# A change to a kernel

A Trainium2 kernel in raw Bass. Each change is traced through the code before it is run; then its result is given, and at the end why.

## The kernel

This version passes the check below. Parts that the changes do not touch are left out, as marked.

~~~python
from contextlib import ExitStack
import concourse.bass as bass
from concourse import mybir
F32 = mybir.dt.float32
I32 = mybir.dt.int32
BF16 = mybir.dt.bfloat16
ALU = mybir.AluOpType
ACT = mybir.ActivationFunctionType
P = 128
D = 128
TILES = 4
G = P * TILES
EPS = 1e-5
# ... lines 14 to 16 left out
SRC, DSTC, SCAT, PAY, LAST, FIRST, DINV, WROW = 0, 4, 8, 12, 20, 24, 28, 32
REC = 36
PEN_B, KEEP_B, KEEP_F, W_F = 0, 1, 2, 3
WEIGHTS = ["W0", "Wq", "Wk", "We", "Wv", "M1S", "M1D", "M2", "U1X", "U1A", "U2", "G1", "G2"]
VECTORS = ["b0", "mb1", "mb2", "c1", "c2", "bq", "bk", "be", "bv", "gb1", "gamma", "beta", "gb2"]
class Step:
    def __init__(self, j, unroll, off):
        self.j, self.unroll, self.off = j, unroll, off
        self.fixed = isinstance(j, int)
    def lin(self, mult=1, add=0, div=1):
        return self.j * (mult * (self.unroll // div)) + (mult * (self.off // div) + add)
    def slot(self, count=2):
        return self.off % count
def wait(eng, sem, value):
    if isinstance(value, int) and value <= 0:
        return
    eng.wait_ge(sem, value)
def uses(count, k, ring):
    return (count + ring - 1 - k) // ring
def run_groups(eng, count, unroll, stages, first=0):
    deepest = max(lag for lag, _ in stages)
    first = max(first, -(-(deepest + 4) // unroll))
    last = (count - 1) // unroll
    def at(j, u):
        for lag, work in stages:
            step = Step(j, unroll, u - lag)
            if step.fixed and not 0 <= step.lin() < count:
                continue
            work(step)
    for t in range(first * unroll):
        at(t // unroll, t % unroll)
    with eng.Fori(first, last) as j:
        for u in range(unroll):
# ... lines 50 to 55 stand in the diff
        self.counts = []
        self.passed = self.sem("passed")
    def hold(self, eng, sem, value):
        if isinstance(value, int):
            wait(eng, sem, value)
            return
        eng.wait_ge(sem, value)
        eng.sem_inc(self.passed, 1)
    def sb(self, name, shape, dt=F32):
        return self.ctx.enter_context(self.nc.sbuf_tensor(f"{self.name}_{name}", shape, dt))
    def two(self, name, shape, dt=F32, count=2):
        return [self.sb(f"{name}{i}", shape, dt) for i in range(count)]
    def bank(self, name):
        return self.ctx.enter_context(self.nc.psum_tensor(f"{self.name}_bank_{name}", [P, G], F32))
    def sem(self, name):
        self.counts.append(self.ctx.enter_context(self.nc.semaphore(f"{self.name}_{name}")))
        return self.counts[-1]
    def sem2(self, name, count=2):
        return [self.sem(f"{name}{i}") for i in range(count)]
    def swdge2(self, name, count=2):
        return [self.nc.alloc_semaphore(f"{self.name}_{name}{i}") for i in range(count)]
    def block(self):
        self.ctx.callback(self.clear)
        return self.ctx.enter_context(self.nc.Block())
    def clear(self):
        numbers = sorted(sem.num for sem in self.counts)
        start = 0
        for i, number in enumerate(numbers):
            if i + 1 == len(numbers) or numbers[i + 1] != number + 1:
                self.nc.gpsimd.sem_clear(range(numbers[start], number + 1))
                start = i + 1
        self.nc.all_engine_barrier()
def tile(buf, c):
    return buf[:, c * D:(c + 1) * D]
def tiles3(buf):
    return buf[:, :].rearrange("p (c d) -> p c d", c=TILES)
def cols_of(table, g, width):
    return table[:, bass.ds(g * width, width)]
def flat(along, g, what):
    return along[bass.ds(g, 1), what, :].rearrange("a g -> (a g)").partition_broadcast(P)
def edge_rows(table, g, base=0):
    return table[bass.ds(g * G + base, G), :].rearrange("(c p) d -> p c d", p=P)
# ... lines 98 to 107 stand in the diff
    def stats(self, v, s, rows, ready=None):
        k = s.slot(4)
        if ready is not None:
            v.wait_ge(ready, s.lin(1, 1))
        for c in range(TILES):
            ins = v.bn_stats(self.st[k][:, 6 * c:6 * c + 6], tile(rows, c))
        ins.then_inc(self.st_done, 1)
    def moments(self, v, s):
        k = s.slot(4)
        v.wait_ge(self.st_done, s.lin(1, 1))
        v.sem_inc(self.settled, 1)
        for c in range(TILES):
            ins = v.bn_aggr(self.mv[k][:, 2 * c:2 * c + 2], self.st[k][:, 6 * c:6 * c + 6])
        ins.then_inc(self.mv_done, 1)
    def root(self, a, s):
        k = s.slot(4)
        a.wait_ge(self.mv_done, s.lin(1, 1))
        a.activation(self.sd[k][:, :], self.mv[k][:, 1::2], ACT.Sqrt, bias=self.eps).then_inc(self.sd_done, 1)
    def invert(self, v, s):
        k = s.slot(4)
        v.wait_ge(self.sd_done, s.lin(1, 1))
        v.reciprocal(self.rs[k][:, :], self.sd[k][:, :]).then_inc(self.rs_done, 1)
    def masked(self, v, s, mask):
        k = s.slot(4)
        v.wait_ge(self.rs_done, s.lin(1, 1))
        v.tensor_tensor(self.rm[k][:, :], self.rs[k][:, :], mask, ALU.mult).then_inc(self.rm_done, 1)
# ... lines 134 to 138 left out
    def scale(self, v, s, rows, out, out_done, masked=False):
        k = s.slot(4)
        v.wait_ge(self.rm_done if masked else self.rs_done, s.lin(1, 1))
        factor = self.rm[k] if masked else self.rs[k]
        for c in range(TILES):
            ins = v.tensor_scalar(tile(out, c), tile(rows, c), self.mv[k][:, 2 * c:2 * c + 1],
                                  factor[:, c:c + 1], ALU.subtract, ALU.mult)
        ins.then_inc(out_done, 1)
    def scale_a(self, a, s, rows, out, out_done):
        k = s.slot(4)
        a.wait_ge(self.rm_done, s.lin(1, 1))
        for c in range(TILES):
            ins = a.activation(tile(out, c), tile(rows, c), ACT.Identity, bias=self.rm[k][:, c:c + 1],
                               scale=self.rs[k][:, c:c + 1])
        ins.then_inc(out_done, 1)
class Weights:
    def __init__(self, room):
# ... lines 156 to 161 left out
        self.ident = room.sb("ident", [P, P])
# ... lines 163 to 165 left out
        self.eps = room.sb("eps", [P, 1])
# ... lines 167 to 182 left out
    def t(self, i):
        return self.turned[:, i * D:(i + 1) * D]
# ... lines 185 to 187 left out
    def row(self, name):
        i = VECTORS.index(name)
        return self.rows[:, i * D:(i + 1) * D]
def prepare_weights(nc, w, mats_in, vec_cols, vec_rows, wrow_in):
    with ExitStack() as ctx:
        room = Room(nc, ctx, "prep")
# ... lines 194 to 201 left out
        rest = room.sb("rest", [P, D])
        part = room.sb("part", [P, D], BF16)
# ... lines 204 to 211 left out
        block = room.block()
        @block.sync
        def _(sp):
            sp.dma_start(w.mats[:, :], mats_in).then_inc(loaded, 16)
            sp.dma_start(w.cols[:, :], vec_cols).then_inc(loaded, 16)
            sp.dma_start(w.rows[:, :], vec_rows.rearrange("k d -> (k d)").partition_broadcast(P)).then_inc(loaded, 16)
            sp.dma_start(w.wcol[:, :], wrow_in).then_inc(loaded, 16)
# ... lines 219 to 291 left out
            def split(row, parts):
                keep(v.memset(parts[:, :], 0.0))
                keep(v.tensor_copy(rest[:, :], row))
                for i in range(3):
                    keep(v.tensor_copy(part[:, :], rest[:, :]))
                    at = slice(32 * i, 32 * i + 1)
                    keep(v.tensor_copy(parts[at, :], part[at, :]))
                    keep(v.tensor_tensor(rest[:, :], rest[:, :], part[:, :], ALU.subtract))
# ... lines 300 to 302 left out
def prepare_edges(nc, w, ng, nodes, ints_in, ew_in, along, facts, slots):
    with ExitStack() as ctx:
        room = Room(nc, ctx, "edges")
# ... lines 306 to 308 left out
        al = room.sb("along", [ng, 4, G])
# ... lines 310 to 313 left out
        rec = room.sb("rec", [P, ng, REC], I32)
# ... lines 315 to 325 left out
        block = room.block()
        @block.sync
        def _(sp):
# ... lines 329 to 332 left out
            sp.dma_start(slots.rearrange("(a b) c -> a b c", a=125), iota_id[:, :, :]).then_inc(stored, 16)
            sp.wait_ge(alongs, 1)
            sp.dma_start(along, al[:, :, :]).then_inc(stored, 16)
            sp.wait_ge(rec_ok, 1)
            sp.dma_start(facts, rec[:, :, :]).then_inc(stored, 16)
            sp.wait_ge(stored, 48)
        @block.gpsimd
        def _(pool):
            nc.gpsimd.iota(iota_id[:, :, 1], pattern=[[1, nodes // 125]], base=0,
                           channel_multiplier=nodes // 125).then_inc(ids, 1)
            nc.gpsimd.memset(iota_id[:, :, 0], NO_ROW).then_inc(ids, 1)
            nc.gpsimd.iota(f["pos"][:, :], pattern=[[1, G]], base=0, channel_multiplier=G,
                           allow_small_or_imprecise_dtypes=True).then_inc(posed, 1)
            nc.gpsimd.iota(rec[:, :, PAY:PAY + 2 * TILES:2], pattern=[[G, ng], [P, TILES]], base=0,
                           channel_multiplier=1).then_inc(posed, 1)
# ... lines 348 to 364 left out
            keep(v.tensor_scalar(f["first"][:, :], al[:, KEEP_F, :], -1.0, 1.0, ALU.mult, ALU.add))
# ... lines 366 to 407 left out
        def _(a):
            a.wait_ge(ready, 1)
            a.activation(f["begin"][:, :], f["deg"][:, :], ACT.Sqrt).then_inc(rooted, 1)
        @block.tensor
        def _(pe):
# ... lines 413 to 417 left out
            for k in range(2):
                ins = pe.transpose(ps_e[0:ng, 256 + k:257 + k], crow[:, k, 0:ng], w.ident[0:1, 0:1])
            ins.then_inc(col_back, 1)
            pe.wait_ge(ready, 2)
            for i, (k, at) in enumerate(TURN):
                for c in range(TILES):
                    pe.transpose(ps[i][:, c * ng:(c + 1) * ng], f[k][:, c * P:(c + 1) * P], w.ident[0:ng, 0:ng])
            for c in range(TILES):
# ... lines 426 to 433 stand in the diff
        xin, u, z, x2, x3b, z4, o = (room.two(k, [P, G], count=4) for k in "xin u z x2 x3b z4 o".split())
        x1T, rT, x3T, hT, hsq = (room.two(k, [P, G]) for k in "x1T rT x3T hT hsq".split())
        junk2 = room.sb("junk2", [P, G])
        junk4 = room.sb("junk4", [P, G])
        st = room.two("st", [P, 6 * TILES])
        mv = room.two("mv", [P, 2 * TILES])
        sd23, hst = (room.two(k, [P, 2 * TILES]) for k in "sd23 hst".split())
        rs23 = room.two("rs23", [P, 2 * TILES], count=4)
        rs4 = room.two("rs4", [P, TILES], count=4)
        sd1, rs1, sq2, hm2, hvar, sdh, rsh, sq4, sd4 = (
            room.two(k, [P, TILES]) for k in "sd1 rs1 sq2 hm2 hvar sdh rsh sq4 sd4".split())
        rec = room.two("rec", [P, REC], I32)
        got = room.two("got", [P, 2 * TILES], I32)
        ps_t1, ps_t3, ps_u, ps_w, ps_z, ps_h = (room.bank(k) for k in ("t1", "t3", "u", "w", "z", "h"))
# ... lines 448 to 453 stand in the diff
        def rows(table, s):
            at = min(s.lin(G), nodes - G) if s.fixed else s.lin(G)
            return table[bass.ds(at, G), :].rearrange("(p c) d -> p (c d)", c=TILES)
        def each_tile(factors):
            return factors.unsqueeze(2).broadcast_to([P, TILES, D])
        block = room.block()
        @block.sync
        def _(sp):
            def load(s):
                k = s.slot(4)
                room.hold(sp, done["u"], s.lin(1, -3))
                sp.dma_start(xin[k][:, :], rows(x, s)).then_inc(x_in[k], 16)
            def store(s, table, buf, written, landed):
                k = s.slot(4)
                if s.fixed and s.lin() == count - 1:
# ... lines 469 to 476 stand in the diff
        @block.vector
        def _(v):
            def stats1(s):
                k = s.slot()
                v.wait_ge(done["y"], s.lin(1, 1))
                for c in range(TILES):
                    ins = v.bn_stats(st[k][:, 6 * c:6 * c + 6], tile(xin[s.slot(4)], c))
                ins.then_inc(done["st"], 1)
            def moments1(s):
                k = s.slot()
                v.wait_ge(done["st"], s.lin(1, 1))
# ... lines 488 to 490 left out
                ins.then_inc(done["mv"], 1)
            def invert1(s):
# ... lines 493 to 495 left out
            def scale1(s):
# ... lines 497 to 502 left out
            def add_mlp(s):
                k4 = s.slot(4)
                v.wait_ge(done["zp"], s.lin(1, 1))
                wait(v, done["x2"], s.lin(1, -3))
                v.tensor_tensor(z[k4][:, :], ps_z[:, :], u[k4][:, :], ALU.add).then_inc(done["z"], 1)
            def invert23(s):
                k = s.slot()
                v.wait_ge(done["sd23"], s.lin(1, 1))
                wait(v, done["x2"], s.lin(1, -3))
                v.reciprocal(rs23[s.slot(4)][:, :], sd23[k][:, :]).then_inc(done["rs23"], 1)
            def scale3(s):
# ... lines 514 to 520 left out
            def moments_h(s):
# ... lines 522 to 524 left out
            def square_h(s):
# ... lines 526 to 528 left out
            def var_h(s):
# ... lines 530 to 532 left out
            def clamp_h(s):
# ... lines 534 to 536 left out
            def invert_h(s):
# ... lines 538 to 540 left out
            def add_gcn(s):
# ... lines 542 to 544 left out
                for c in range(TILES):
                    ins = v.scalar_tensor_tensor(out=tile(z4[k4], c), in0=tile(ps_p[k], c), scalar=rsh[k][:, c:c + 1],
                                                 in1=tile(x3b[k4], c), op0=ALU.mult, op1=ALU.add)
                ins.then_inc(done["z4"], 1)
            def invert4(s):
                k = s.slot()
# ... lines 551 to 559 stand in the diff
                k = s.slot()
                a.wait_ge(done["mv"], s.lin(1, 1))
                a.activation(sd1[k][:, :], mv[k][:, 1::2], ACT.Sqrt, bias=w.eps[:, :]).then_inc(done["sd1"], 1)
            def mlp_in(s):
                k = s.slot()
                a.wait_ge(done["t1"], s.lin(1, 1))
                a.copy(x1T[k][:, :], ps_t1[:, :]).then_inc(done["x1T"], 1)
            def mlp_mid(s):
# ... lines 568 to 570 left out
            def squares2(s):
# ... lines 572 to 576 left out
            def root23(s):
# ... lines 578 to 580 left out
                a.activation(sd23[k][:, TILES:2 * TILES], sq2[k][:, :], ACT.Sqrt, bias=w.eps2[:, :],
                             scale=(1.0 + EPS) / D).then_inc(done["sd23"], 1)
            def gcn_in(s):
                k = s.slot()
                a.wait_ge(done["t3"], s.lin(1, 1))
                a.activation(x3T[k][:, :], ps_t3[:, :], ACT.Identity, bias=w.neggb2[:, :]).then_inc(done["x3T"], 1)
            def gcn_mid(s):
# ... lines 588 to 590 left out
                a.activation(hT[k][:, :], ps_w[:, :], ACT.Relu, bias=w.col("gb1")).then_inc(done["hT"], 1)
            def square_h(s):
                k = s.slot()
                a.wait_ge(done["hT"], s.lin(1, 1))
                a.activation(hsq[k][:, :], hT[k][:, :], ACT.Square).then_inc(done["hsq"], 1)
            def root_h(s):
                k = s.slot()
                a.wait_ge(done["hvar"], s.lin(1, 1))
                a.activation(sdh[k][:, :], hvar[k][:, :], ACT.Sqrt, bias=w.eps[:, :]).then_inc(done["sdh"], 1)
            def squares4(s):
                k, k4 = s.slot(), s.slot(4)
                a.wait_ge(done["z4"], s.lin(1, 1))
                for c in range(TILES):
                    ins = a.activation(tile(junk4, c), tile(z4[k4], c), ACT.Square, accum_out=sq4[k][:, c:c + 1])
                ins.then_inc(done["sq4"], 1)
            def root4(s):
# ... lines 607 to 619 stand in the diff
            def mlp1(s):
                k = s.slot()
                pe.wait_ge(done["x1T"], s.lin(1, 1))
                wait(pe, done["rT"], s.lin())
                pe.matmul(ps_u[:, :], w.u1c[:, :], x1T[k][:, :], start=True, stop=True).then_inc(done["ua"], 1)
            def mlp2(s):
# ... lines 626 to 628 left out
                for c in range(TILES):
                    pe.matmul(tile(ps_z, c), w.ones16[:, :], w.c2s[:, :], start=True, stop=False)
                    ins = pe.matmul(tile(ps_z, c), tile(rT[k], c), w.u2c[:, :], start=False, stop=True)
                ins.then_inc(done["zp"], 1)
# ... lines 633 to 638 stand in the diff
            def gcn1(s):
                k = s.slot()
                pe.wait_ge(done["x3T"], s.lin(1, 1))
                wait(pe, done["hT"], s.lin())
                pe.matmul(ps_w[:, :], w.g1c[:, :], x3T[k][:, :], start=True, stop=True).then_inc(done["wa"], 1)
            def gcn2(s):
                k = s.slot()
                pe.wait_ge(done["hT"], s.lin(1, 1))
                wait(pe, done["z4"], s.lin(1, -1))
                for c in range(TILES):
                    pe.matmul(tile(ps_p[k], c), tile(hT[k], c), w.g2c[:, :], start=True, stop=True)
                wait(pe, done["hst"], s.lin())
                for c in range(TILES):
                    pe.matmul(ps_h[:, TILES + c:TILES + c + 1], tile(hT[k], c), w.mean_col[:, :], start=True, stop=True)
                pe.wait_ge(done["hsq"], s.lin(1, 1))
# ... lines 654 to 660 stand in the diff
            def add_b0(s):
                k4 = s.slot(4)
                pool.wait_ge(x_in[k4], s.lin(16, 16, div=4))
                pool.tensor_tensor(tiles3(xin[k4]), tiles3(xin[k4]), over_tiles(w.row("b0")), ALU.add).then_inc(done["y"], 1)
            def scale2(s):
                k4 = s.slot(4)
                pool.wait_ge(done["rs23"], s.lin(1, 1))
                wait(pool, x2_out[k4], s.lin(16, 0, div=4))
                pool.tensor_tensor(tiles3(x2[k4]), tiles3(z[k4]), each_tile(rs23[k4][:, 0:TILES]), ALU.mult).then_inc(done["x2"], 1)
            def scale4(s):
                k4 = s.slot(4)
                pool.wait_ge(done["rs4"], s.lin(1, 1))
# ... lines 673 to 678 stand in the diff
                pool.dma_start(rec[k][:, :], cols_of(facts, s.lin(), REC)).then_inc(rec_in[k], 16)
            def put_slots(s):
                k = s.slot()
                room.hold(pool, rec_in[k], s.lin(16, 16, div=2))
                for c in range(TILES):
                    pool.indirect_dma_start(slots, bass.IndirectOffsetOnAxis(rec[k][:, SCAT + c:SCAT + c + 1], 0),
                                            rec[k][:, PAY + 2 * c:PAY + 2 * c + 2], None, bounds_check=top,
                                            oob_is_err=False).then_inc(put[k], 16)
            def find_load(s):
                k = s.slot()
                room.hold(pool, found[k], s.lin(16 * TILES, 0, div=2))
                pool.dma_start(rec[k][:, :], cols_of(facts, s.lin(), REC)).then_inc(rec_in[k], 16)
            def find_slots(s):
# ... lines 692 to 694 left out
                for c in range(TILES):
                    pool.indirect_dma_start(got[k][:, 2 * c:2 * c + 2], None, slots,
                                            bass.IndirectOffsetOnAxis(rec[k][:, SRC + c:SRC + c + 1], 0),
                                            bounds_check=top, oob_is_err=False).then_inc(found[k], 16)
            def keep_slots(s):
                k = s.slot()
                room.hold(pool, found[k], s.lin(16 * TILES, 16 * TILES, div=2))
                pool.dma_start(cols_of(mapped, s.lin(), 2 * TILES),
                               got[k][:, :]).then_inc(kept[k], 16)
            def paced(base, groups, loops, stages):
                def dense_time(t):
# ... lines 706 to 711 stand in the diff
                            dense_time(2 * s.lin() + part + base)
# ... lines 713 to 718 stand in the diff
                    dense_time(t)
            paced(0, half, ng, [(1, put_slots), (0, put_load)])
            for k in range(2):
                pool.wait_ge(put[k], 16 * TILES * uses(ng, k, 2))
# ... lines 723 to 838 stand in the diff
        room = Room(nc, ctx, "max")
        mask = room.two("mask", [P, TILES], I32, count=4)
        mi = room.two("mi", [P, 2 * TILES], I32, count=4)
        flags = room.two("flags", [P, 2, G], count=4)
        wr = room.two("wr", [P, G], count=4)
        xs, xd, xdT, ag, x2 = (room.two(k, [P, G], count=4) for k in "xs xd xdT ag x2".split())
        xsT, pre, hT, rT, zT = (room.two(k, [P, G]) for k in "xsT pre hT rT zT".split())
        ps_d, ps_s, ps_h, ps_m, ps_r, ps_u = (room.bank(k) for k in "dshmru")
        ps_z = [room.bank("z0"), room.bank("z1")]
        nz = Norm(room, "nz", w.eps[:, :])
        done = {k: room.sem(k + "_done") for k in "turnd turns xsT spread ha pre hT ma max ra rT ua zT turnz x2".split()}
        mask_in, mi_in, flags_in, wr_in, xd_in, xs_in, x2_out = (
            room.sem2(k, 4) for k in ("mask_in", "mi_in", "flags_in", "wr_in", "xd_in", "xs_in", "x2_out"))
        over_in = room.swdge2("over_in", 4)
        block = room.block()
# ... lines 854 to 856 left out
        def _(sp):
            def load(s):
# ... lines 859 to 861 left out
                sp.dma_start(mi[k][:, :], cols_of(mapped, g, 2 * TILES)).then_inc(mi_in[k], 16)
                sp.dma_start(tiles3(xs[k]), edge_rows(s1, g)).then_inc(xs_in[k], 16)
                room.hold(sp, done["turnd"], s.lin(1, -3))
                sp.dma_start(tiles3(xd[k]), edge_rows(t1, g)).then_inc(xd_in[k], 16)
                room.hold(sp, done["pre"], s.lin(1, -3))
                sp.dma_start(wr[k][:, :], flat(along, g, W_F)).then_inc(wr_in[k], 16)
# ... lines 868 to 870 left out
            def load_mask(s):
                k = s.slot(4)
                room.hold(sp, done["x2"], s.lin(1, -3))
                at = group(s) * REC + FIRST
                sp.dma_start(mask[k][:, :], facts[:, bass.ds(at, TILES)]).then_inc(mask_in[k], 16)
            def store(s):
                k = s.slot(4)
                room.hold(sp, done["x2"], s.lin(1, 1))
                sp.dma_start(edge_rows(t2, group(s), nodes), tiles3(x2[k])).then_inc(x2_out[k], 16)
            run_groups(sp, ng, 4, [(0, load), (4, load_mask), (8, store)])
            for k in range(4):
                sp.wait_ge(x2_out[k], 16 * uses(ng, k, 4))
        @block.gpsimd
        def _(pool):
            top = pool.to_reg(rows_all - 1)
            def overlay(s):
# ... lines 887 to 889 left out
                for c in range(TILES):
                    pool.indirect_dma_start(tile(xs[k], c), None, t1,
                                            bass.IndirectOffsetOnAxis(mi[k][:, 2 * c:2 * c + 1], 0),
                                            bounds_check=top, oob_is_err=False).then_inc(over_in[k], 16)
            run_groups(pool, ng, 4, [(0, overlay)])
        @block.tensor
        def _(pe):
# ... lines 897 to 915 left out
            def message(s):
                k = s.slot()
                pe.wait_ge(done["hT"], s.lin(1, 1))
                wait(pe, done["max"], s.lin())
                pe.matmul(ps_m[:, :], w.mat("M2"), hT[k][:, :], start=True, stop=True).then_inc(done["ma"], 1)
# ... lines 921 to 1003 left out
        room = Room(nc, ctx, "att")
        rec = room.two("rec", [P, REC], I32, count=4)
        mi = room.two("mi", [P, 2 * TILES], I32, count=4)
        keep, keep2, ea, xs, xd, xsT, xdT, x3, x3n, x3s, sc, pr = (
            room.two(k, [P, G], count=4) for k in "keep keep2 ea xs xd xsT xdT x3 x3n x3s sc pr".split())
# ... lines 1009 to 1011 left out
        ns = Norm(room, "ns", w.eps[:, :])
        done = {k: room.sem(k + "_done") for k in
                ("turnd turns turne xsT eT spread qa q eva ev ka qk qke sca sc pr va m sum zT turnz x3 x3n x3s").split()}
        keep2_in = room.sem2("keep2_in", 4)
        rec_in, mi_in, keep_in, ea_in, xd_in, x3_out, x3n_out, x3s_out = (
            room.sem2(k, 4) for k in ("rec_in", "mi_in", "keep_in", "ea_in", "xd_in", "x3_out", "x3n_out", "x3s_out"))
        xs_in = room.swdge2("xs_in", 4)
        block = room.block()
# ... lines 1020 to 1038 left out
            def store(s):
                k = s.slot(4)
                g = s.lin()
                room.hold(sp, done["x3s"], s.lin(1, 1))
                sp.dma_start(edge_rows(s3, g), tiles3(x3s[k])).then_inc(x3s_out[k], 16)
            def store_dst(s):
                k = s.slot(4)
                g = s.lin()
                room.hold(sp, done["x3"], s.lin(1, 1))
                sp.dma_start(edge_rows(d3, g), tiles3(x3[k])).then_inc(x3_out[k], 16)
                room.hold(sp, done["x3n"], s.lin(1, 1))
                sp.dma_start(edge_rows(t3, g), tiles3(x3n[k])).then_inc(x3n_out[k], 16)
# ... lines 1051 to 1057 left out
            def gather(s):
                k = s.slot(4)
                room.hold(pool, done["turns"], s.lin(1, -3))
                room.hold(pool, done["x3s"], s.lin(1, -3))
                room.hold(pool, mi_in[k], s.lin(16, 16, div=4))
                for c in range(TILES):
                    pool.indirect_dma_start(tile(xs[k], c), None, t2,
                                            bass.IndirectOffsetOnAxis(mi[k][:, 2 * c + 1:2 * c + 2], 0),
                                            bounds_check=top, oob_is_err=False).then_inc(xs_in[k], 16)
# ... lines 1067 to 1081 left out
            def turn(s, buf, bank, arrived, per, freed, over):
                k = s.slot(4)
                pe.wait_ge(arrived[k], s.lin(per, per, div=4))
                wait(pe, freed, s.lin())
                for c in range(TILES):
                    ins = pe.transpose(tile(bank, c), tile(buf[k], c), w.ident[:, :])
                ins.then_inc(over, 1)
# ... lines 1089 to 1167 left out
            def dst_out(s):
                k = s.slot(4)
                wait(v, x3_out[k], s.lin(16, 0, div=4))
                wait(v, done["x3n"], s.lin(1, -3))
                nz.scale(v, s, ps_z, x3[k], done["x3"], masked=True)
# ... lines 1173 to 1197 left out
            def src_out(s):
                k = s.slot(4)
                wait(a, x3s_out[k], s.lin(16, 0, div=4))
                a.wait_ge(xs_in[k], s.lin(64, 64, div=4))
                ns.scale_a(a, s, xs[k], x3s[k], done["x3s"])
# ... lines 1203 to 1224 left out
def gcn_layer(nc, w, ng, nodes, facts, along, mapped, own_t, src_t, last, next_t=None, next_s=None, d3=None, out=None):
    with ExitStack() as ctx:
        room = Room(nc, ctx, "gcn2" if last else "gcn1")
        rec = room.two("rec", [P, REC], I32, count=4)
        mi = room.two("mi", [P, 2 * TILES], I32, count=4)
        flags = room.two("flags", [P, 2, G], count=4)
        xs, xd, o_d = (room.two(k, [P, G], count=4) for k in "xs xd o_d".split())
# ... lines 1232 to 1239 left out
        nd = Norm(room, "nd", w.eps[:, :])
        ns = None if last else Norm(room, "ns", w.eps[:, :])
        weight = w.mat("G2") if last else w.mat("G1")
        bias = w.row("gb2") if last else w.row("gb1")
        done = {k: room.sem(k + "_done") for k in
                "turns turnd xsT ws sum sT pd psr cd rd hd hg hb od rs hs sg os".split()}
        rec_in, mi_in, flags_in, xd_in, xs_in, x3_in, os_out = (
            room.sem2(k, 4) for k in ("rec_in", "mi_in", "flags_in", "xd_in", "xs_in", "x3_in", "os_out"))
        over_in = room.swdge2("over_in", 4)
        od_out = room.swdge2("od_out", 4) if last else room.sem2("od_out", 4)
        block = room.block()
# ... lines 1251 to 1272 left out
            def store(s):
                k = s.slot(4)
                g = s.lin()
                room.hold(sp, done["os"], s.lin(1, 1))
                sp.dma_start(edge_rows(next_s, g), tiles3(o_s[k])).then_inc(os_out[k], 16)
                room.hold(sp, done["od"], s.lin(1, 1))
                sp.dma_start(edge_rows(next_t, g), tiles3(o_d[k])).then_inc(od_out[k], 16)
# ... lines 1280 to 1356 left out
        def _(v):
# ... lines 1358 to 1362 left out
            def sum_up(s):
# ... lines 1364 to 1367 left out
                first = s.fixed and s.lin() == 0
# ... lines 1369 to 1376 left out
            def dst_bias(s):
                k, k4 = s.slot(), s.slot(4)
                dinv = rec[k4][:, DINV:DINV + TILES].bitcast(F32)
                v.wait_ge(rec_in[k4], s.lin(16, 16, div=4))
# ... lines 1381 to 1388 left out
            def dst_gamma(s):
# ... lines 1390 to 1392 left out
                v.tensor_tensor(tiles3(g_d[k]), tiles3(h_d[k]), over_tiles(w.row("gamma")), ALU.mult).then_inc(done["hg"], 1)
            def dst_beta(s):
                k = s.slot()
                v.wait_ge(done["hg"], s.lin(1, 1))
                v.tensor_tensor(tiles3(g_d[k]), tiles3(g_d[k]), over_tiles(w.row("beta")), ALU.add).then_inc(done["hb"], 1)
            def src_beta(s):
# ... lines 1399 to 1401 left out
                v.tensor_tensor(tiles3(o_s[k4]), tiles3(g_s[k4]), over_tiles(w.row("beta")), ALU.add).then_inc(done["os"], 1)
            def add_x3(s):
# ... lines 1404 to 1406 left out
                v.tensor_tensor(r_d[k][:, :], c_d[k][:, :], x3[k4][:, :], ALU.add).then_inc(done["rd"], 1)
# ... lines 1408 to 1423 left out
        def _(a):
# ... lines 1425 to 1435 left out
            def src_relu(s):
# ... lines 1437 to 1439 left out
                a.activation(r_s[k][:, :], ps_ps[k][:, :], ACT.Relu).then_inc(done["rs"], 1)
# ... lines 1441 to 1456 left out
def build(nc, x, ints, ew, edge_attr, mats, cols, rows, wrow, out):
    nodes = x.shape[0]
    ng = ew.shape[0]
    def table(name, shape, dt=F32):
        return nc.dram_tensor(name, shape, dt).ap()
    facts = table("facts", [P, ng * REC], I32)
    along = table("along", [ng, 4, G])
    slots = table("slots", [nodes, 2], I32)
    mapped = table("mapped", [P, ng * 2 * TILES], I32)
    t1, s1 = table("t1", [ng * G, D]), table("s1", [ng * G, D])
    t2 = table("t2", [nodes + ng * G, D])
    t3, s3, d3 = table("t3", [ng * G, D]), table("s3", [ng * G, D]), table("d3", [ng * G, D])
    th, sh = table("th", [ng * G, D]), table("sh", [ng * G, D])
    with ExitStack() as ctx:
# ... lines 1471 to 1478 stand in the diff
        gcn_layer(nc, w, ng, nodes, facts, along, mapped, th, sh, True, d3=d3, out=out)
def kernel(**inputs):
    import numpy as np
    import concourse.bacc as bacc
    from concourse.bass_utils import run_bass_kernel_spmd as run
    a = {k: np.ascontiguousarray(v) for k, v in inputs.items()}
    nodes, d = a["x"].shape
    edges = a["src"].shape[0]
    ng = -(-edges // G)
# ... lines 1488 to 1491 left out
    before = np.concatenate([np.full((1,), nodes + 1, np.int32), dst[:-1]])
    after = np.concatenate([dst[1:], np.full((1,), nodes + 1, np.int32)])
# ... lines 1494 to 1515 left out
~~~

## The check

Each version is built for the chip and then run in the instruction-level simulator with its race detector on. The run must end, and the outputs must be finite and agree with the reference within bounds. A version can fail by a data race, a semaphore race, a deadlock, NaN or inf, wrong values, a read of memory that it has not written, or a refusal by the build. The simulator fills memory that was never written with NaN and refuses most reads of bytes that still belong to an earlier tile. The race detector takes semaphore waits and drains, with what follows from them, as order. Queue order serves between TensorE's matmuls and transposes, except in the row-tile case below; on another engine it does not order a compute instruction's write after an earlier compute instruction's read, whatever the distance. It also counts as data races, when nothing orders them, two engines on one PSUM bank and 32-partition quadrant, reads included; two matmuls from different row tiles of one tiling mode into one bank and quadrant; and two Pool instructions in which different Q7 cores both read or both write the same 16 partitions, the cores being counted from each operand's start partition. A wait on an engine's compute instruction covers its earlier compute instructions. Most reads of SBUF or PSUM bytes last written under another tensor's name are refused, padding included.

## Change 1, to the kernel above

~~~diff
--- before.py
+++ after.py
@@ -50,6 +50,27 @@
             at(j, u)
     for t in range(last * unroll, count + deepest):
         at(t // unroll, t % unroll)
+class Lone(Step):
+    def slot(self, count=2):
+        return 0
+class Beside:
+    def __init__(self, late, work):
+        self.late, self.work = late, work
+def run_beside(eng, count, stages):
+    def placed(b):
+        def stage(s):
+            if s.off % 4 != b.late % 4:
+                return
+            m = Lone(s.j, 1, -(b.late // 4))
+            if not m.fixed or m.lin() >= 0:
+                b.work(m)
+        return stage
+    run_groups(eng, count, 4, [(0, placed(b)) if isinstance(b, Beside) else b for b in stages])
+    rounds = -(-count // 4)
+    rest = [(4 * m + b.late, i, b, m) for i, b in enumerate(stages) if isinstance(b, Beside)
+            for m in range(rounds) if 4 * m + b.late >= count]
+    for _, _, b, m in sorted(rest, key=lambda r: r[:2]):
+        b.work(Lone(0, 1, m))
 class Room:
     def __init__(self, nc, ctx, name):
         self.nc, self.ctx, self.name = nc, ctx, name
@@ -98,10 +119,10 @@
 def over_tiles(row):
     return row.unsqueeze(1).broadcast_to([P, TILES, D])
 class Norm:
-    def __init__(self, room, name, eps_col):
-        self.st = room.two(f"{name}_st", [P, 6 * TILES], count=4)
-        self.mv = room.two(f"{name}_mv", [P, 2 * TILES], count=4)
-        self.sd, self.rs, self.rm = (room.two(f"{name}_{k}", [P, TILES], count=4) for k in ("sd", "rs", "rm"))
+    def __init__(self, room, name, eps_col, ring=4):
+        self.st = room.two(f"{name}_st", [P, 6 * TILES], count=ring)
+        self.mv = room.two(f"{name}_mv", [P, 2 * TILES], count=ring)
+        self.sd, self.rs, self.rm = (room.two(f"{name}_{k}", [P, TILES], count=ring) for k in ("sd", "rs", "rm"))
         self.st_done, self.settled, self.mv_done, self.sd_done, self.rs_done, self.rm_done = (
             room.sem(f"{name}_{k}") for k in ("st_done", "st_settled", "mv_done", "sd_done", "rs_done", "rm_done"))
         self.eps = eps_col
@@ -426,8 +447,10 @@
                 ins = pe.transpose(ps[0][:, (TILES + c) * ng:(TILES + c + 1) * ng], f["pay"][:, c * P:(c + 1) * P],
                                    w.ident[0:ng, 0:ng])
             ins.then_inc(turned, 1)
-def dense_pass(nc, w, ng, nodes, x, out, t2, facts, slots, mapped):
+def dense_pass(nc, w, ng, nodes, x, out, t2, facts, along, slots, mapped, t1, s1):
     count = -(-nodes // G)
+    rounds = -(-count // 4)
+    assert rounds == ng
     half = -(-(count // 2) // 4) * 4
     with ExitStack() as ctx:
         room = Room(nc, ctx, "dense")
@@ -448,6 +471,16 @@
         ps_p = [room.bank("p0"), room.bank("p1")]
         names = ("y st settled mv sd1 rs1 u t1 x1T ua rT zp z sq2 sd23 rs23 x2 x3b t3 x3T wa hT hsq pp hst hm2 "
                  "hvar0 hvar sdh rsh z4 sq4 sd4 rs4 o").split()
+        e_rec = room.sb("e_rec", [P, REC], I32)
+        e_mask = room.sb("e_mask", [P, TILES], I32)
+        e_keep, e_xs, e_xd, e_ys, e_yd, e_hT, e_x1, e_x1s = (
+            room.sb("e_" + k, [P, G]) for k in "keep xs xd ys yd hT x1 x1s".split())
+        e_state = room.sb("e_state", [P, 1])
+        e_nd = Norm(room, "e_nd", w.eps[:, :], ring=1)
+        e_ns = Norm(room, "e_ns", w.eps[:, :], ring=1)
+        edge = {k: room.sem("e_" + k) for k in
+                "rec_in keep_in mask_in turn scan state wsum ys yd ydb x1 x1s x1_out x1s_out".split()}
+        e_xs_in, e_xd_in = room.swdge2("e_x_in")
         done = {k: room.sem(k + "_done") for k in names}
         x_in, x2_out, o_out = room.sem2("x_in", 4), room.sem2("x2_out", 4), room.sem2("o_out", 4)
         rec_in, put, found, kept = (room.swdge2(k) for k in ("rec_in", "put", "found", "kept"))
@@ -469,8 +502,27 @@
                     sp.wait_ge(landed[(count - 2) % 4], 16 * ((count - 2) // 4 + 1))
                 room.hold(sp, written, s.lin(1, 1))
                 sp.dma_start(rows(table, s), buf[k][:, :]).then_inc(landed[k], 16)
-            run_groups(sp, count, 4, [(0, load), (8, lambda s: store(s, t2, x2, done["x2"], x2_out)),
-                                      (13, lambda s: store(s, out, o, done["o"], o_out))])
+            def load_edges(m):
+                room.hold(sp, e_xd_in, m.lin(64))
+                sp.dma_start(e_rec[:, :], cols_of(facts, m.lin(), REC)).then_inc(edge["rec_in"], 16)
+            def load_keep(m):
+                room.hold(sp, edge["scan"], m.lin())
+                sp.dma_start(e_keep[:, :], flat(along, m.lin(), KEEP_F)).then_inc(edge["keep_in"], 16)
+            def load_mask(m):
+                room.hold(sp, edge["x1"], m.lin())
+                sp.dma_start(e_mask[:, :], facts[:, bass.ds(m.lin(REC, LAST), TILES)]).then_inc(edge["mask_in"], 16)
+            def store_src(m):
+                room.hold(sp, edge["x1s"], m.lin(1, 1))
+                sp.dma_start(edge_rows(s1, m.lin()), tiles3(e_x1s)).then_inc(edge["x1s_out"], 16)
+            def store_dst(m):
+                room.hold(sp, edge["x1"], m.lin(1, 1))
+                sp.dma_start(edge_rows(t1, m.lin()), tiles3(e_x1)).then_inc(edge["x1_out"], 16)
+            run_beside(sp, count, [(0, load), (8, lambda s: store(s, t2, x2, done["x2"], x2_out)),
+                                   (13, lambda s: store(s, out, o, done["o"], o_out)),
+                                   Beside(0, load_edges), Beside(1, load_keep), Beside(5, load_mask),
+                                   Beside(9, store_src), Beside(10, store_dst)])
+            sp.wait_ge(edge["x1s_out"], 16 * ng)
+            sp.wait_ge(edge["x1_out"], 16 * ng)
             for k in range(4):
                 sp.wait_ge(x2_out[k], 16 * uses(count, k, 4))
                 sp.wait_ge(o_out[k], 16 * uses(count, k, 4))
@@ -551,9 +603,45 @@
                 v.wait_ge(done["sd4"], s.lin(1, 1))
                 wait(v, done["o"], s.lin(1, -3))
                 v.reciprocal(rs4[s.slot(4)][:, :], sd4[k][:, :]).then_inc(done["rs4"], 1)
-            run_groups(v, count, 4, [(8, moments_h), (1, invert1), (5, invert23), (8, square_h), (1, scale1),
-                                     (8, var_h), (5, scale3), (8, clamp_h), (0, stats1), (10, invert4), (3, add_mlp),
-                                     (0, moments1), (8, invert_h), (8, add_gcn)])
+            def edge_scan(m):
+                v.wait_ge(edge["keep_in"], m.lin(16, 16))
+                v.wait_ge(edge["turn"], m.lin(1, 1))
+                wait(v, edge["wsum"], m.lin())
+                wait(v, edge["state"], m.lin())
+                first = m.fixed and m.lin() == 0
+                v.tensor_tensor_scan(e_hT[:, :], e_keep[:, :], ps_t1[:, :], 0.0 if first else e_state[:, :],
+                                     ALU.mult, ALU.add).then_inc(edge["scan"], 1)
+            def edge_state(m):
+                v.wait_ge(edge["scan"], m.lin(1, 1))
+                v.tensor_copy(e_state[:, :], e_hT[:, G - 1:G]).then_inc(edge["state"], 1)
+            def edge_src_add(m):
+                v.wait_ge(e_xs_in, m.lin(64, 64))
+                v.tensor_tensor(tiles3(e_ys), tiles3(e_xs), over_tiles(w.row("b0")), ALU.add).then_inc(edge["ys"], 1)
+            def edge_dst_add(m):
+                v.wait_ge(e_xd_in, m.lin(64, 64))
+                v.wait_ge(edge["wsum"], m.lin(1, 1))
+                v.tensor_tensor(e_yd[:, :], ps_t3[:, :], e_xd[:, :], ALU.add).then_inc(edge["yd"], 1)
+            def edge_dst_bias(m):
+                v.wait_ge(edge["yd"], m.lin(1, 1))
+                v.tensor_tensor(tiles3(e_yd), tiles3(e_yd), over_tiles(w.row("b0")), ALU.add).then_inc(edge["ydb"], 1)
+            def edge_src_out(m):
+                wait(v, edge["x1s_out"], m.lin(16))
+                e_ns.scale(v, m, e_ys, e_x1s, edge["x1s"])
+            def edge_mask(m):
+                v.wait_ge(edge["mask_in"], m.lin(16, 16))
+                e_nd.masked(v, m, e_mask[:, :].bitcast(F32))
+            def edge_dst_out(m):
+                wait(v, edge["x1_out"], m.lin(16))
+                e_nd.scale(v, m, e_yd, e_x1, edge["x1"], masked=True)
+            run_beside(v, count, [
+                (8, moments_h), (1, invert1), (5, invert23), (8, square_h), Beside(6, lambda m: e_nd.invert(v, m)),
+                (1, scale1), (8, var_h), Beside(6, edge_mask), (5, scale3), (8, clamp_h), Beside(4, edge_dst_bias),
+                (0, stats1), (10, invert4), Beside(5, lambda m: e_ns.invert(v, m)), (3, add_mlp), (0, moments1),
+                Beside(4, lambda m: e_nd.stats(v, m, e_yd, edge["ydb"])), Beside(5, edge_src_out),
+                Beside(6, edge_dst_out), (8, invert_h), (8, add_gcn), Beside(4, lambda m: e_nd.moments(v, m)),
+                Beside(2, edge_src_add), Beside(2, edge_scan), Beside(3, edge_state),
+                Beside(3, lambda m: e_ns.stats(v, m, e_ys, edge["ys"])), Beside(3, edge_dst_add),
+                Beside(3, lambda m: e_ns.moments(v, m))])
         @block.scalar
         def _(a):
             def root1(s):
@@ -607,13 +695,16 @@
                 k = s.slot()
                 a.wait_ge(done["sq4"], s.lin(1, 1))
                 a.activation(sd4[k][:, :], sq4[k][:, :], ACT.Sqrt, bias=w.eps[:, :], scale=1.0 / D).then_inc(done["sd4"], 1)
-            run_groups(a, count, 4, [(6, gcn_in), (2, mlp_in), (4, squares2), (8, root_h), (4, root23), (9, squares4),
-                                     (2, mlp_mid), (9, root4), (6, gcn_mid), (0, root1), (6, square_h)])
+            run_beside(a, count, [(6, gcn_in), (2, mlp_in), (4, squares2), (8, root_h), (4, root23), (9, squares4),
+                                  (2, mlp_mid), (9, root4), (6, gcn_mid), (0, root1), (6, square_h),
+                                  Beside(4, lambda m: e_ns.root(a, m)), Beside(5, lambda m: e_nd.root(a, m))])
         @block.tensor
         def _(pe):
             def turn1(s):
                 pe.wait_ge(done["u"], s.lin(1, 1))
                 wait(pe, done["x1T"], s.lin())
+                if s.off % 4 == 1:
+                    pe.wait_ge(edge["scan"], s.lin(1, 1, div=4))
                 for c in range(TILES):
                     ins = pe.transpose(tile(ps_t1, c), tile(u[s.slot(4)], c), w.ident[:, :])
                 ins.then_inc(done["t1"], 1)
@@ -633,6 +724,10 @@
             def turn3(s):
                 pe.wait_ge(done["x3b"], s.lin(1, 1))
                 wait(pe, done["x3T"], s.lin())
+                if s.fixed and s.lin() == 0:
+                    pe.wait_ge(edge["yd"], 1)
+                if s.off % 4 == 2:
+                    pe.wait_ge(edge["yd"], s.lin(1, 2, div=4))
                 for c in range(TILES):
                     ins = pe.transpose(tile(ps_t3, c), tile(x3b[s.slot(4)], c), w.ident[:, :])
                 ins.then_inc(done["t3"], 1)
@@ -654,7 +749,20 @@
                 for c in range(TILES):
                     ins = pe.matmul(ps_h[:, c:c + 1], tile(hsq[k], c), w.mean_col[:, :], start=True, stop=True)
                 ins.then_inc(done["pp"], 1)
-            run_groups(pe, count, 4, [(6, turn3), (2, turn1), (3, mlp2), (7, gcn2), (2, mlp1), (6, gcn1)])
+            def edge_turn(m):
+                pe.wait_ge(e_xs_in, m.lin(64, 64))
+                wait(pe, done["x1T"], m.lin(4, 1))
+                for c in range(TILES):
+                    ins = pe.transpose(tile(ps_t1, c), tile(e_xs, c), w.ident[:, :])
+                ins.then_inc(edge["turn"], 1)
+            def edge_product(m):
+                pe.wait_ge(edge["scan"], m.lin(1, 1))
+                wait(pe, done["x3T"], m.lin(4, -2))
+                for c in range(TILES):
+                    ins = pe.matmul(tile(ps_t3, c), tile(e_hT, c), w.t(0), start=True, stop=True)
+                ins.then_inc(edge["wsum"], 1)
+            run_beside(pe, count, [(6, turn3), (2, turn1), (3, mlp2), Beside(2, edge_turn), (7, gcn2),
+                                   Beside(3, edge_product), (2, mlp1), (6, gcn1)])
         @block.gpsimd
         def _(pool):
             top = pool.to_reg(nodes - 1)
@@ -673,6 +781,18 @@
                 wait(pool, o_out[k4], s.lin(16, 0, div=4))
                 pool.tensor_tensor(tiles3(o[k4]), tiles3(z4[k4]), each_tile(rs4[k4][:, :]), ALU.mult).then_inc(done["o"], 1)
             works = [(X2_LAG, scale2), (O_LAG, scale4), (0, add_b0)]
+            def gather_edges(m, part):
+                if part == 0:
+                    room.hold(pool, edge["rec_in"], m.lin(16, 16))
+                    room.hold(pool, edge["turn"], m.lin())
+                    room.hold(pool, edge["ys"], m.lin())
+                if part == 2:
+                    room.hold(pool, edge["yd"], m.lin())
+                buf, at, arrived = ((e_xs, SRC, e_xs_in), (e_xd, DSTC, e_xd_in))[part // 2]
+                for c in range(2 * (part % 2), 2 * (part % 2) + 2):
+                    pool.indirect_dma_start(tile(buf, c), None, x,
+                                            bass.IndirectOffsetOnAxis(e_rec[:, at + c:at + c + 1], 0),
+                                            bounds_check=top, oob_is_err=False).then_inc(arrived, 16)
             def put_load(s):
                 k = s.slot()
                 room.hold(pool, put[k], s.lin(16 * TILES, 0, div=2))
@@ -706,6 +826,8 @@
                     for lag, work in works:
                         if 0 <= t - lag < count:
                             work(Step(0, 4, t - lag))
+                    if t < 4 * ng:
+                        gather_edges(Lone(0, 1, t // 4), t % 4)
                 def dense_at(s, part):
                     if s.fixed:
                         if 2 * s.lin() + part < groups:
@@ -713,6 +835,7 @@
                         return
                     for lag, work in works:
                         work(Step(s.j, 4, 2 * s.off + part + base - lag))
+                    gather_edges(Lone(s.j, 1, base // 4), 2 * s.off + part)
                 run_groups(pool, loops, 2, [(0, lambda s: dense_at(s, 0))] + stages + [(0, lambda s: dense_at(s, 1))],
                            first=2 + max(lag for lag, _ in works) // 4)
                 for t in range(base + 2 * loops, base + groups):
@@ -723,116 +846,6 @@
             paced(half, count + O_LAG - half, ng, [(2, keep_slots), (1, find_slots), (0, find_load)])
             for k in range(2):
                 pool.wait_ge(kept[k], 16 * uses(ng, k, 2))
-def sum_layer(nc, w, ng, nodes, x, facts, along, t1, s1):
-    with ExitStack() as ctx:
-        room = Room(nc, ctx, "sum")
-        keep, xs, xd, ys, yd, hT, x1, x1s = (room.two(k, [P, G], count=4) for k in "keep xs xd ys yd hT x1 x1s".split())
-        rec = room.two("rec", [P, REC], I32, count=4)
-        mask = room.two("mask", [P, TILES], I32, count=4)
-        ps_t = [room.bank(f"t{i}") for i in range(2)]
-        ps_w = [room.bank(f"w{i}") for i in range(2)]
-        nd = Norm(room, "nd", w.eps[:, :])
-        ns = Norm(room, "ns", w.eps[:, :])
-        done = {k: room.sem(k + "_done") for k in "turn scan wsum ys yd ydb x1 x1s".split()}
-        rec_in, keep_in, mask_in, x1_out, x1s_out = (
-            room.sem2(k, 4) for k in ("rec_in", "keep_in", "mask_in", "x1_out", "x1s_out"))
-        x_in = room.swdge2("x_in", 4)
-        block = room.block()
-        @block.sync
-        def _(sp):
-            def load(s):
-                k = s.slot(4)
-                room.hold(sp, x_in[k], s.lin(128, 0, div=4))
-                sp.dma_start(rec[k][:, :], cols_of(facts, s.lin(), REC)).then_inc(rec_in[k], 16)
-                room.hold(sp, done["scan"], s.lin(1, -3))
-                sp.dma_start(keep[k][:, :], flat(along, s.lin(), KEEP_F)).then_inc(keep_in[k], 16)
-                room.hold(sp, done["x1"], s.lin(1, -3))
-                sp.dma_start(mask[k][:, :], facts[:, bass.ds(s.lin(REC, LAST), TILES)]).then_inc(mask_in[k], 16)
-            def store(s):
-                k = s.slot(4)
-                room.hold(sp, done["x1s"], s.lin(1, 1))
-                sp.dma_start(edge_rows(s1, s.lin()), tiles3(x1s[k])).then_inc(x1s_out[k], 16)
-                room.hold(sp, done["x1"], s.lin(1, 1))
-                sp.dma_start(edge_rows(t1, s.lin()), tiles3(x1[k])).then_inc(x1_out[k], 16)
-            run_groups(sp, ng, 4, [(0, load), (4, store)])
-            for k in range(4):
-                sp.wait_ge(x1_out[k], 16 * uses(ng, k, 4))
-                sp.wait_ge(x1s_out[k], 16 * uses(ng, k, 4))
-        @block.gpsimd
-        def _(pool):
-            top = pool.to_reg(nodes - 1)
-            def gather(s):
-                k = s.slot(4)
-                room.hold(pool, done["turn"], s.lin(1, -3))
-                room.hold(pool, done["ys"], s.lin(1, -3))
-                room.hold(pool, done["yd"], s.lin(1, -3))
-                room.hold(pool, rec_in[k], s.lin(16, 16, div=4))
-                for c in range(TILES):
-                    for buf, at in ((xs, SRC), (xd, DSTC)):
-                        pool.indirect_dma_start(tile(buf[k], c), None, x,
-                                                bass.IndirectOffsetOnAxis(rec[k][:, at + c:at + c + 1], 0),
-                                                bounds_check=top, oob_is_err=False).then_inc(x_in[k], 16)
-            run_groups(pool, ng, 4, [(0, gather)])
-        @block.tensor
-        def _(pe):
-            def turn(s):
-                k, k4 = s.slot(), s.slot(4)
-                pe.wait_ge(x_in[k4], s.lin(128, 128, div=4))
-                wait(pe, done["scan"], s.lin(1, -1))
-                for c in range(TILES):
-                    ins = pe.transpose(tile(ps_t[k], c), tile(xs[k4], c), w.ident[:, :])
-                ins.then_inc(done["turn"], 1)
-            def product(s):
-                k = s.slot()
-                pe.wait_ge(done["scan"], s.lin(1, 1))
-                wait(pe, done["yd"], s.lin(1, -1))
-                for c in range(TILES):
-                    ins = pe.matmul(tile(ps_w[k], c), tile(hT[s.slot(4)], c), w.t(0), start=True, stop=True)
-                ins.then_inc(done["wsum"], 1)
-            run_groups(pe, ng, 4, [(1, product), (0, turn)])
-        @block.vector
-        def _(v):
-            def scan(s):
-                k, k4 = s.slot(), s.slot(4)
-                wait(v, done["wsum"], s.lin(1, -3))
-                v.wait_ge(keep_in[k4], s.lin(16, 16, div=4))
-                v.wait_ge(done["turn"], s.lin(1, 1))
-                wait(v, done["scan"], s.lin())
-                first = s.fixed and s.lin() == 0
-                v.tensor_tensor_scan(hT[k4][:, :], keep[k4][:, :], ps_t[k][:, :],
-                                     0.0 if first else hT[k4 - 1][:, G - 1:G], ALU.mult, ALU.add).then_inc(done["scan"], 1)
-            def src_add(s):
-                k = s.slot(4)
-                v.wait_ge(x_in[k], s.lin(128, 128, div=4))
-                v.tensor_tensor(tiles3(ys[k]), tiles3(xs[k]), over_tiles(w.row("b0")), ALU.add).then_inc(done["ys"], 1)
-            def dst_add(s):
-                k, k4 = s.slot(), s.slot(4)
-                v.wait_ge(done["wsum"], s.lin(1, 1))
-                v.tensor_tensor(yd[k4][:, :], ps_w[k][:, :], xd[k4][:, :], ALU.add).then_inc(done["yd"], 1)
-            def dst_bias(s):
-                k = s.slot(4)
-                v.wait_ge(done["yd"], s.lin(1, 1))
-                v.tensor_tensor(tiles3(yd[k]), tiles3(yd[k]), over_tiles(w.row("b0")), ALU.add).then_inc(done["ydb"], 1)
-            def src_out(s):
-                k = s.slot(4)
-                wait(v, x1s_out[k], s.lin(16, 0, div=4))
-                ns.scale(v, s, ys[k], x1s[k], done["x1s"])
-            def dst_mask(s):
-                k = s.slot(4)
-                v.wait_ge(mask_in[k], s.lin(16, 16, div=4))
-                nd.masked(v, s, mask[k][:, :].bitcast(F32))
-            def dst_out(s):
-                k = s.slot(4)
-                wait(v, x1_out[k], s.lin(16, 0, div=4))
-                nd.scale(v, s, yd[k], x1[k], done["x1"], masked=True)
-            run_groups(v, ng, 4, [(1, lambda s: ns.invert(v, s)), (2, lambda s: nd.invert(v, s)), (0, scan),
-                                  (2, dst_mask), (1, src_out), (1, dst_add), (2, dst_out), (1, dst_bias), (0, src_add),
-                                  (1, lambda s: nd.stats(v, s, yd[s.slot(4)], done["ydb"])),
-                                  (0, lambda s: ns.stats(v, s, ys[s.slot(4)], done["ys"])),
-                                  (1, lambda s: nd.moments(v, s)), (0, lambda s: ns.moments(v, s))])
-        @block.scalar
-        def _(a):
-            run_groups(a, ng, 4, [(1, lambda s: nd.root(a, s)), (0, lambda s: ns.root(a, s))])
 def max_layer(nc, w, ng, nodes, facts, along, ew_row, mapped, t1, s1, t2):
     rows_all = ng * G
     with ExitStack() as ctx:
@@ -1471,8 +1484,7 @@
         w = Weights(Room(nc, ctx, "w"))
         prepare_weights(nc, w, mats, cols, rows, wrow)
         prepare_edges(nc, w, ng, nodes, ints, ew, along, facts.rearrange("p (g r) -> p g r", r=REC), slots)
-        dense_pass(nc, w, ng, nodes, x, out, t2, facts, slots, mapped)
-        sum_layer(nc, w, ng, nodes, x, facts, along, t1, s1)
+        dense_pass(nc, w, ng, nodes, x, out, t2, facts, along, slots, mapped, t1, s1)
         max_layer(nc, w, ng, nodes, facts, along, ew, mapped, t1, s1, t2)
         attention_layer(nc, w, ng, nodes, facts, along, edge_attr, mapped, t2, t3, s3, d3)
         gcn_layer(nc, w, ng, nodes, facts, along, mapped, t3, s3, False, next_t=th, next_s=sh)
~~~

### Trace

1. Hunks in order.
 - `Lone`, `Beside`, `run_beside`: edge work at dense times 4m+late, with leftovers emitted after `run_groups`.
 - `Norm` gains `ring`.
 - `dense_pass` takes `along, t1, s1` and asserts `rounds == ng`.
 - New single SBUF buffers `e_rec` to `e_state`, two ring-1 Norms, 15 `edge` semaphores, and `e_xs_in`, `e_xd_in`.
 - SP: three loads and two stores.
 - Vector: scan, state copy, adds, Norm stages.
 - Scalar: two roots.
 - TensorE: `turn1` and `turn3` gain waits; `edge_turn` writes `ps_t1`, `edge_product` writes `ps_t3`.
 - Pool: `gather_edges` in four parts.
 - `sum_layer` and its call go.

2. Does the index arithmetic cover each m once? `m = Lone(s.j, 1, -(b.late // 4))` at u = late%4 gives m = j - late//4, so t = 4m+late. The zero-lag entry is filtered by `0 <= step.lin() < count` in the fixed part, and `rest` takes exactly `4 * m + b.late >= count`. On TensorE first = ceil(11/4) = 3, on Vector ceil(14/4) = 4, on SP ceil(17/4) = 5, so m is never negative in the loops. `m.lin(64)` is 64m and `m.lin(REC, LAST)` is 36m+20. `Lone.slot` is 0, matching ring 1. Coverage closes.

3. Space and operands. The eight [P, G] floats add 16 KiB per partition. The printed dense buffers of that shape are 28+10+2 = 40, or 80 KiB, far from the roughly 208 KiB usable. PSUM has t1, t3, u, w, z, h, p0, p1: eight banks, none added. The scan has one PSUM input, `ps_t1`; `edge_dst_add` has one, `ps_t3`. The Trainium skill's PSUM page allows one PSUM tensor input to a VectorE instruction. The scan's initial value is 0.0 for m=0 and `e_state` afterwards, written by `edge_state(m-1)` and waited on by `wait(v, edge["state"], m.lin())`. Legal.

4. `ps_t1` sharing. At t=4m+2, TensorE does `turn1` of group 4m, then `edge_turn(m)`, which waits `x1T >= 4m+1`: Scalar has read group 4m. The transpose can then write. The scan waits `turn >= m+1`. At t=4m+3, `turn1` of group 4m+1 has s.off%4 = 1 and waits `scan >= s.lin(1, 1, div=4)` = m+1. For m=0, group 1 waits 1; in the loop u=3, off=1, giving j+1. No other engine meets the bank out of order.
 End: if count = 4·ng-2, group 4·ng-3 is real and waits `scan >= ng`. But `edge_turn(ng-1)` is at t = 4·ng-2 = count, so it lies in `rest`, after that `turn1` on the same in-order queue. That residue hangs. With count = 4·ng or 4·ng-1, `edge_turn` is inside the range, and this spot closes.

5. `ps_t3` sharing. At t=4m+3 `turn3` handles group 4m-3; then `edge_product(m)` waits `x3T >= 4m-2`, meaning group 4m-3 is read. The next `turn3`, group 4m-2 at t=4m+4, must wait until `edge_dst_add(m)` has read the bank.
 First: group 0 waits `yd >= 1`, correct after product 0. Group 1 is at t=7, before `edge_product(1)` in the list. Group 2 at t=8 has off%4 = 2 and waits 0+2 = 2, correct for product 1. Middle: group 38 waits 9+2 = 11, product 10 being the one in front.
 Loop form: u=0, off=-6, -6//4 = -2, value j, and m = j-1 gives m+1 = j. Correct.

6. Last trip of the same wait. Does every such wait have a producer? `yd` rises once per m in 0..ng-1, so its final value is ng. Group g = 4(ng-1)+2 = 4·ng-2 waits `s.lin(1, 2, div=4)` = (ng-1)+2 = ng+1. It exists when count is 4·ng or 4·ng-1. With count=20, ng=5: group 18 waits `yd >= 4+2 = 6`, while increments stop at 5. The m behind the wait is ng, a product that does not exist. The special line covers only group 0; nothing caps the end. TensorE would stop there for ever, with `t3` never reaching 19.

7. Which residue holds? `rounds == ng` permits count = 4·ng-3 to 4·ng. `setup_inputs` is left out, so the residue is not printed. Counts 4·ng and 4·ng-1 hang by step 6 and 4·ng-2 hangs by step 4. Only 4·ng-3 escapes: groups 4·ng-3 and 4·ng-2 then do not exist. Node counts must divide by 125. 10000, 20000 and 100000 give 20, 40 and 196, all 4·ng; 25000 would give 49, which escapes. The printed Pool pacing also limits it: `dense_at` in the loop has no count guard, which rules out, for example, count 98 with ng 25.

8. `e_rec` reuse. `load_edges(m+1)` waits only `e_xd_in >= 64(m+1)`, while parts 0 and 1 read `e_rec[:, SRC+c]` and increment `e_xs_in`. The removed code waited for 128 on one semaphore covering both. Does the xd wait cover the xs reads? The xd gathers are issued later on Pool. The DMA page says a later descriptor's completion does not establish an earlier one's write; for its reads on the same engine it does so only within one queue. If the offsets are consumed when Pool generates descriptors, they precede the xd issue. This is a possible weakness, not established from printed lines.

9. Other reuse. `e_xs` is refilled after `turn >= m` and `ys >= m`; `e_xd` after `yd >= m`. `e_keep` is refilled after `scan >= m`, and `e_mask` after `x1 >= m`, which follows the masked multiply through `rm_done`. `e_hT` is rewritten after `wsum >= m` and `state >= m`. `e_ys` of m+1 is written at t=4m+6, after `edge_src_out(m)` at 4m+5 on Vector; the later `ns` stages wait, but queue order does not order a write after an earlier read. `load_edges`, through Pool, carries no x1s wait. However `edge_src_out(m)` is followed by waits on semaphores that Vector itself raised later, such as `st_done` or `mv` at time 4m+5, and a wait covers earlier instructions. That closes it. `e_yd` and the Norm buffers close similarly.

10. Pool loop. For base and s, t = base+4j+2·off+part; `Lone(s.j, 1, base // 4)` with part 2·off+part matches, since half is a multiple of 4. The fixed path is guarded by `t < 4 * ng`. Both `e_xs_in` and `e_xd_in` reach 64·ng. SP's final waits of 16·ng match ng stores.

11. Weighing. The strongest fault is step 6: a wait for `yd` of ng+1, certain on every schedule for two of the four residues, and step 4 makes a third hang. The `e_rec` doubt ranks below, as it rests on how offsets are read. Only count = 4·ng-3 would let the version through. The forecast is a hang near the end of the dense pass.

Verdict before the run: it deadlocks (chance of passing: 33 in 100).

### Result

The version deadlocked.

~~~text
DeadlockException: Deadlock detected!
simulate(): machine quiescent with 25 timeline(s) still parked — deadlock:
  core 0 I-2180: parked on SemWait { wait: SyncWait { sync_type: semaphore, id: 183, ant_name: Some("dense_sdh_done"), wait_mode: sem_ge_imm, wait_value: Some(193), wait_reg: None }, receive_overhead_ns: 7 }
  core 0 I-2999: parked on SemWait { wait: SyncWait { sync_type: semaphore, id: 173, ant_name: Some("dense_t3_done"), wait_mode: sem_ge_imm, wait_value: Some(195), wait_reg: None }, receive_overhead_ns: 8 }
  core 0 I-3974: parked on SemWait { wait: SyncWait { sync_type: semaphore, id: 147, ant_name: Some("dense_e_yd"), wait_mode: sem_ge_imm, wait_value: Some(50), wait_reg: None }, receive_overhead_ns: 29 }
[cut]
~~~

## Trying a fix

Step 6 found it. `dense_e_yd` stops at `ng` = 49, but `turn3` of group 194 waits `s.lin(1, 2, div=4)` = 48+2 = 50. Hence `dense_t3_done` lacks 195. Only this wait needs exempting: product 48 precedes group 190, whose wait for 49 already covers it.

~~~diff
--- before.py
+++ after.py
@@ -727,5 +727,5 @@
                 if s.fixed and s.lin() == 0:
                     pe.wait_ge(edge["yd"], 1)
-                if s.off % 4 == 2:
+                if s.off % 4 == 2 and not (s.fixed and s.lin() == 4 * ng - 2):
                     pe.wait_ge(edge["yd"], s.lin(1, 2, div=4))
                 for c in range(TILES):
~~~

Group 194 is emitted at time 200, outside the TensorE loop, so its index is a plain integer and the exemption applies. No edge product remains to share `ps_t3` with it. The leftover edge stages for m = 48 all have producers. The main risk is the doubt of step 8, which the deadlock may have hidden: `load_edges` waits for `e_xd_in` alone although the xs gathers also use `e_rec`. That weighs less than the closed end. Chance of passing: 82 in 100.

The patched version passed the check.

The run confirms that exempting group 194 removes the hang and that nothing behind it fails; the patched version was not run on a chip. The patch cures the fault and gives up no overlap, since no edge product follows group 190. The doubt of step 8 did not show in the check. Group counts other than 4·`ng` stay unmended: there `edge_product` of the last m falls into `rest`, behind waits that need it.

## Why change 1 failed

The rule comes from the code: a `wait_ge` above the semaphore's final count never passes. Before the change, `sum_layer` kept its products in banks of its own, `ps_w`, and `product` waited `yd` with `s.lin(1, -1)`, so each wait looked back to an edge group that existed. `turn3` had no edge wait at all. A chip's TensorE would wait for ever too (not run).

The trace in hindsight. Step 6 decided it. Step 1 is false in "15 `edge` semaphores": the list names 14. Step 9 is false in "`st_done` or `mv` at time 4m+5": in that round `moments1` stands before `edge_src_out`. A printed wait that closes the gap is the next round's `moments1`, on the `st` that `stats1` raises at 4m+6. Step 7 had to leave the residue open because `setup_inputs` is left out; the result leaves 196 groups: with 195, product 48 (t = 195) would fall into `rest`, and TensorE would park at group 190 on 49. A count of 4·ng-1 therefore hangs, as steps 6 and 7 say, but at that earlier wait and not at the one for ng+1. So step 4's third residue is not this case. Steps 7 and 11 are false in letting 4·ng-3 escape: there `edge_product(ng-1)`, at t = 4·ng-1, lies in `rest`, while `turn3` of group 4·ng-6 waits earlier on TensorE for `yd >= ng`, so that residue hangs too. The `e_rec` doubt of step 8 stands unchanged in the patched version, so the check accepts it; for the chip it stays open.

To carry over. When periodic work is threaded into a pipeline that outlasts it, compute each cross-wait's value for the last groups and compare it with the semaphore's final count, as well as for the first trip and the loop.
